# A change to a kernel

A Trainium2 kernel in Tile. Each change is traced through the code before it is run; then its result is given, and at the end why.

## The inputs

The reference program's inputs, by name, type and shape:

~~~text
L0_attn_x: float32 [8, 256, 128]
L0_attn_in_w: float32 [256, 128]
L0_attn_in_b: float32 [256]
L0_attn_conv_w: float32 [256, 1, 4]
L0_attn_conv_b: float32 [256]
L0_attn_xp_w: float32 [32, 256]
L0_attn_xp_b: float32 [32]
L0_attn_out_w: float32 [128, 16]
L0_attn_out_b: float32 [128]
L0_ffn_w1_w: float32 [512, 128]
L0_ffn_w1_s: float32 [512]
L0_ffn_w2_w: float32 [512, 128]
L0_ffn_w2_s: float32 [512]
L0_ffn_h1_w: float32 [512, 512]
L0_ffn_h1_s: float32 [512]
L0_ffn_h2_w: float32 [512, 512]
L0_ffn_h2_s: float32 [512]
L0_ffn_w3_w: float32 [128, 512]
L0_ffn_w3_s: float32 [128]
L1_attn_wq: float32 [128, 1024]
L1_attn_wk: float32 [128, 1024]
L1_attn_wv: float32 [128, 1024]
L1_attn_wo: float32 [1024, 128]
L1_attn_W1: float32 [16, 64, 64]
L1_attn_b1: float32 [16, 1, 64]
L1_attn_theta: float32 [16, 64, 1]
L1_attn_theta_bias: float32 [16, 1, 1]
L1_attn_alpha: float32 [64]
L1_attn_gamma: float32 [16, 1, 64]
L1_attn_beta: float32 [16, 1, 64]
L1_ffn_gate_w: float32 [8, 128]
L1_ffn_gate_b: float32 [8]
L1_ffn_w1: float32 [8, 128, 512]
L1_ffn_b1: float32 [8, 512]
L1_ffn_w2: float32 [8, 512, 128]
L1_ffn_b2: float32 [8, 128]
L1_ffn_sw1: float32 [128, 512]
L1_ffn_sb1: float32 [512]
L1_ffn_sw2: float32 [512, 128]
L1_ffn_sb2: float32 [128]
~~~

## The kernel

This version passes the check below. Parts that the changes do not touch are left out, as marked.

~~~python
from contextlib import ExitStack
import numpy as np
import concourse.bacc as bacc
import concourse.bass as bass
import concourse.tile as tile
from concourse import mybir
from concourse._compat import with_exitstack
from concourse.bass_utils import run_bass_kernel_spmd
from concourse.masks import make_identity
F32 = mybir.dt.float32
AF = mybir.ActivationFunctionType
ALU = mybir.AluOpType
AX = mybir.AxisListType
P = 128
B, S, D = 8, 256, 128
NS = 16
DI = 256
FF = 512
H, HD, K = 16, 64, 64
HH = H // 2
NCH = S // K
NBP = B // 2
HC = H * HD
E = 8
NE = E + 1
TB = NBP * P
NT = NCH * NBP
NJ = 2 * B * S // P + E - 1
GJ = 3
NG = NJ // GJ
CAP = B * S
NXG = E * CAP + (NJ - 2 * B * S // P) * P
SLOTS = (0, 2, 3, 5, 1, 4)
EARLY, ROUTE = 8, 5
FFN = ((0, 8), (1, 8), (2, 8), (3, 8), (4, 2))
SHARED = ((4, 4), (5, 4), (14, 2), (15, 4), (16, 2))
ROUTED = ((6, 4), (7, 6), (8, 6), (9, 6), (10, 6), (11, 6), (12, 6))
FETCHES = ((13, 8), (14, 8), (15, 8), (16, 8))
C_EW2, C_EB1, C_EB2 = FF, 2 * FF, 2 * FF + 4
NEW = C_EB2 + D
I32 = mybir.dt.int32
C_INB, C_CW, C_CB = 0, 2, 10
C_W1S, C_W2S, C_H1S, C_H2S = 12, 16, 20, 24
C_ALPHA, C_INVK = 28, 29
NCOL = C_INVK + 1
R_XPB, R_OUTB, R_GB = 0, 32, 160
NRA = 184
R_B1, R_BE = 0, HC
R_G, R_TH = 0, HC
@with_exitstack
def tile_two_layers(ctx: ExitStack, tc: tile.TileContext, t: dict, out: bass.AP):
    nc = tc.nc
    const = ctx.enter_context(tc.tile_pool(name="const", bufs=1))
    small = ctx.enter_context(tc.tile_pool(name="small", bufs=2))
    ps1 = ctx.enter_context(tc.tile_pool(name="ps1", bufs=4, space=bass.MemoryType.PSUM))
    ps2 = ctx.enter_context(tc.tile_pool(name="ps2", bufs=2, space=bass.MemoryType.PSUM))
    side = {}
    side_ctx = ExitStack()
    side["ffn"] = side_ctx.enter_context(tc.tile_pool(name="ffn", bufs=1, side="right"))
    def bank(name):
        return ps1.tile([P, 512], F32, tag="bank", name=name)
    def two_banks(name):
        return ps2.tile([P, 2, 512], F32, tag="two", name=name)
    def resident(name, shape):
        return const.tile(shape, F32, tag=name, name=name)
    def resident_i(name, shape):
        return const.tile(shape, I32, tag=name, name=name)
    def load(name, shape, pool=const):
        sb = pool.tile(shape, F32, tag=name, name=name)
        nc.sync.dma_start(out=sb, in_=t[name])
        return sb
    ident = resident("ident", [P, P])
    make_identity(nc, ident)
    neg_half = resident("neg_half", [P, H])
    nc.gpsimd.memset(neg_half, -0.5)
    block_ones = resident("block_ones", [P, P])
    nc.gpsimd.memset(block_ones, 0.0)
    nc.gpsimd.memset(block_ones[0:64, 0:64], 1.0)
    nc.gpsimd.memset(block_ones[64:128, 64:128], 1.0)
    earlier = resident("earlier", [P, P])
    nc.gpsimd.memset(earlier, 1.0)
    nc.gpsimd.affine_select(
        out=earlier, in_=earlier, compare_op=ALU.is_gt, fill=0.0, base=0, pattern=[[1, P]],
        channel_multiplier=-1,
    )
    all_ones = resident("all_ones", [P, P])
    nc.gpsimd.memset(all_ones, 1.0)
    restart = resident("restart", [P, E, NBP])
    nc.gpsimd.memset(restart, 1.0)
    nc.gpsimd.memset(restart[:, :, 0:1], 0.0)
    rank = resident("rank", [P, E])
    room = resident("room", [P, E])
    free = resident("free", [P, E])
    for e in range(E):
        nc.gpsimd.memset(rank[:, e : e + 1], float(E - e))
        nc.gpsimd.memset(room[:, e : e + 1], float(e * CAP))
        nc.gpsimd.memset(free[:, e : e + 1], float(e * CAP))
    x1 = [resident(f"x1_{n}", [P, NBP, D]) for n in range(NCH)]
    xnT = [resident(f"xnT_{n}", [P, NBP, P]) for n in range(NCH)]
    xg_dram = tc.dram_tile([NXG, D], F32, name="xg_dram")
    yg_dram = tc.dram_tile([NJ * P, D], F32, name="yg_dram")
    turn = []
    def transfer(**what):
        ins = nc.gpsimd.indirect_dma_start(**what).ins
        tc.add_manual_dep(
            ins, turn[0].name,
            mybir.DependencyInfo(mybir.DependencyClass.NoSync, mybir.DependencyReason.DATA),
            reason="in turn",
        )
        return ins
    def rsqrt(dst, src, scale, eps, width):
        v = small.tile([P, H], F32, tag="rs_v", name="rs_v")
        nc.gpsimd.tensor_scalar(v[:, :width], src, scale, eps, ALU.mult, ALU.add)
        turn[:] = [nc.gpsimd.tensor_tensor(dst, v[:, :width], neg_half[:, :width], ALU.pow).ins]
    pending = []
    def later(f):
        pending.append(f)
    def flush():
        now, pending[:] = pending[:], []
        for f in now:
            f()
    def flush_all():
        while pending:
            flush()
    def ln_stats(src):
        st = small.tile([P, NBP, 6], F32, tag="ln_st", name="ln_st")
        mv = small.tile([P, NBP, 2], F32, tag="ln_mv", name="ln_mv")
        for i in range(NBP):
            nc.vector.bn_stats(st[:, i, :], src[:, i, :])
            nc.vector.bn_aggr(mv[:, i, :], st[:, i, :])
        rstd = small.tile([P, NBP], F32, tag="ln_r", name="ln_r")
        rsqrt(rstd, mv[:, :, 1], 1.0, 1e-5, NBP)
        return mv, rstd
    def ln_apply_T(src, stats, xn, dstT):
        mv, rstd = stats
        pt = bank("ln_pt").rearrange("p (i q) -> p i q", i=NBP)
        for i in range(NBP):
            nc.vector.tensor_scalar(
                xn[:, i, :], src[:, i, :], mv[:, i, 0:1], rstd[:, i : i + 1], ALU.subtract, ALU.mult
            )
            nc.tensor.transpose(pt[:, i, :], xn[:, i, :], ident)
        nc.scalar.copy(dstT, pt)
    ffn = side["ffn"]
    nc.sync.dma_start(out=x1[0], in_=t["x"][0])
    cols = load("cols", [P, NCOL])
    w1 = load("w1", [P, FF], ffn)
    w2 = load("w2", [P, FF], ffn)
    rows_a = resident("rows_a", [P, NRA])
    nc.sync.dma_start(out=rows_a, in_=t["rows_a"].partition_broadcast(P))
    slot = resident_i("slot", [P, NT, 2])
    slot_f = resident("slot_f", [P, NT, 2])
    wgt = resident("wgt", [P, NT, 2])
    eta = resident("eta", [P, NCH, NBP, H])
    te = resident("te", [P, 1])
    kc = resident("kc", [P, D])
    gw = resident("gw", [P, E + H])
    ready = []
    def scatter(tt, k, rows):
        ins = transfer(
            out=xg_dram,
            out_offset=bass.IndirectOffsetOnAxis(ap=slot[:, tt, k : k + 1], axis=0),
            in_=rows,
            in_offset=None,
        )
        tc.declare_no_dep(ins, group="scatter", reason="distinct rows")
        tc.add_to_no_dep_group("scatter", ins)
    def ffn_steps(n):
        s = {}
        def first(m):
            if m == 0:
                s["g"] = ffn.tile([P, 4, TB], F32, tag="g", name="g", bufs=2)
            ms = slice(m * P, (m + 1) * P)
            p1 = bank("p1")
            nc.tensor.matmul(p1, lhsT=w1[:, ms], rhs=xnT[n], start=True, stop=True)
            p2 = bank("p2")
            nc.tensor.matmul(p2, lhsT=w2[:, ms], rhs=xnT[n], start=True, stop=True)
            gs = ffn.tile([P, TB], F32, tag="gs", name="gs", bufs=2)
            nc.scalar.activation(gs, p1, AF.Silu, scale=cols[:, C_W1S + m : C_W1S + m + 1])
            later(
                lambda: nc.vector.scalar_tensor_tensor(
                    s["g"][:, m, :], p2, cols[:, C_W2S + m : C_W2S + m + 1], gs, ALU.mult, ALU.mult
                )
            )
        def hidden(w, c, src, dst, m):
            if m == 0:
                s[dst] = ffn.tile([P, 4, TB], F32, tag="g", name=dst, bufs=2)
            pm = bank("pm")
            for k in range(4):
                nc.tensor.matmul(
                    pm, lhsT=w[:, k, m * P : (m + 1) * P], rhs=s[src][:, k, :],
                    start=(k == 0), stop=(k == 3),
                )
            nc.scalar.activation(s[dst][:, m, :], pm, AF.Gelu, scale=cols[:, c + m : c + m + 1])
        def mix(half):
            if half == 0:
                s["po"] = bank("po0")
                nc.tensor.matmul(
                    s["po"], lhsT=ysp[:, n].rearrange("p x k -> p (x k)"),
                    rhs=out_w.rearrange("p b d -> p (b d)"), start=True, stop=False,
                )
            for bp in (2 * half, 2 * half + 1):
                for k in range(4):
                    nc.tensor.matmul(
                        s["po"][:, bp * D : (bp + 1) * D], lhsT=s["g2"][:, k, bp * P : (bp + 1) * P],
                        rhs=w3[:, k, :], start=False, stop=(bp == NBP - 1 and k == 3),
                    )
            if half == 1:
                later(residual)
        def residual():
            nc.vector.tensor_tensor(
                x1[n], x1[n], s["po"].rearrange("p (b d) -> p b d", b=NBP), ALU.add
            )
            s["stats"] = ln_stats(x1[n])
            later(norm)
        def norm():
            s["xn"] = const.tile([P, NBP, D], F32, tag="xn1", name="xn1")
            ln_apply_T(x1[n], s["stats"], s["xn"], xnT[n])
            nc.gpsimd.tensor_tensor(x1[n], x1[n], kc[:, None, :].to_broadcast([P, NBP, D]), ALU.add)
            later(gates)
        def gates():
            s["pg"] = bank("pg")[:, : NBP * (E + H)].rearrange("p (b c) -> p b c", b=NBP)
            for bp in range(NBP):
                nc.tensor.matmul(s["pg"][:, bp, :], lhsT=xnT[n][:, bp, :], rhs=gw, start=True, stop=True)
            later(scores)
        def scores():
            sg = small.tile([P, NBP, E + H], F32, tag="sg", name="sg")
            nc.vector.tensor_tensor(
                sg, s["pg"], rows_a[:, None, R_GB : R_GB + E + H].to_broadcast([P, NBP, E + H]), ALU.add
            )
            nc.scalar.activation(sg, sg, AF.Sigmoid)
            later(lambda: rates(sg))
        def rates(sg):
            nc.vector.tensor_scalar(eta[:, n], sg[:, :, E : E + H], te, None, ALU.mult)
            s["s"] = sg[:, :, 0:E]
            work = const.tile([P, 7, NBP * E], F32, tag="rt", name="rt")
            s["w"] = [work[:, i, :] for i in range(7)]
            choose(0)
            later(lambda: choose(1))
        def t_e(ap):
            return ap.rearrange("p (t e) -> p t e", e=E)
        def e_t(ap):
            return ap.rearrange("p (e t) -> p e t", e=E)
        mine = slice(n * NBP, (n + 1) * NBP)
        def choose(k):
            shape = [P, NBP, E]
            left = t_e(s["w"][2]) if k else s["s"]
            m = wgt[:, mine, k]
            nc.vector.tensor_reduce(m, left, AX.X, ALU.max)
            eq = t_e(s["w"][k])
            nc.vector.tensor_tensor(eq, left, m.unsqueeze(2).to_broadcast(shape), ALU.is_equal)
            nc.vector.tensor_tensor(eq, eq, rank[:, None, :].to_broadcast(shape), ALU.mult)
            mr = small.tile([P, NBP], F32, tag="tk_mr", name="tk_mr")
            nc.vector.tensor_reduce(mr, eq, AX.X, ALU.max)
            nc.vector.tensor_tensor(eq, eq, mr.unsqueeze(2).to_broadcast(shape), ALU.is_equal)
            if k == 0:
                nc.vector.scalar_tensor_tensor(t_e(s["w"][2]), eq, -4.0, s["s"], ALU.mult, ALU.add)
            else:
                sel = s["w"][3]
                nc.vector.tensor_tensor(sel, s["w"][0], s["w"][1], ALU.add)
                s["pn"] = bank("pn")[:, : 2 * NBP * E].rearrange("p (a c) -> p a c", a=2)
                nc.tensor.matmul(s["pn"][:, 0, :], lhsT=all_ones, rhs=sel, start=True, stop=True)
                nc.tensor.matmul(s["pn"][:, 1, :], lhsT=earlier, rhs=sel, start=True, stop=True)
                later(find_slots)
        def find_slots():
# ... lines 265 to 288 left out
    with tc.tile_pool(name="l0", bufs=1) as l0, tc.tile_pool(name="l0b", bufs=2) as l0b:
# ... lines 290 to 293 left out
        xp_w = l0.tile([P, 2, 2 * NS + 1], F32, tag="xp_w", name="xp_w")
# ... lines 295 to 299 left out
        rows_g = l0.tile([P, 2 * HC], F32, tag="rows_g", name="rows_g")
        nc.sync.dma_start(out=rows_g, in_=t["rows_g"].partition_broadcast(P))
        w3 = load("w3", [P, 4, D], ffn)
        w3s = l0.tile([P, D], F32, tag="w3s", name="w3s")
        nc.sync.dma_start(out=w3s, in_=t["w3s"].partition_broadcast(P))
        out_w = ffn.tile([P, NBP, D], F32, tag="out_w", name="out_w")
# ... lines 306 to 310 left out
        wv = load("wv", [P, HC])
        rows_b = resident("rows_b", [P, 2 * HC])
        nc.sync.dma_start(out=rows_b, in_=t["rows_b"].partition_broadcast(P))
        W0 = load("W1", [P, HH, HD])
# ... lines 315 to 320 left out
        zeros = l0.tile([P, D], F32, tag="zeros", name="zeros")
# ... lines 322 to 326 left out
        def layernorm0(n):
            xn = l0b.tile([P, NBP, D], F32, tag="ln_xn", name="ln_xn")
            ln_apply_T(x1[n], ln_stats(x1[n]), xn, xnT[n])
            nc.gpsimd.tensor_tensor(
                x1[n], x1[n], rows_a[:, None, R_OUTB : R_OUTB + D].to_broadcast([P, NBP, D]), ALU.add
            )
# ... lines 333 to 340 left out
        for half in range(2):
            hp = l0b.tile([P, B, S + 3], F32, tag="hp", name="hp")
# ... lines 343 to 354 left out
            hc = l0.tile([P, B, S], F32, tag=f"hc_{half}", name=f"hc_{half}")
# ... lines 356 to 372 left out
        abT = l0.tile([P, 2, 2, P], F32, tag="abT", name="abT")
        for j in range(2):
# ... lines 375 to 381 left out
            xp = l0b.tile([P, B, 2 * NS], F32, tag="xp", name="xp")
# ... lines 383 to 386 left out
            ab = l0b.tile([P, 2, 2, NBP, NS], F32, tag="ab", name="ab")
            by_parity = "p (bp par) s -> p par bp s"
            ea = l0b.tile([P, B, NS], F32, tag="ea", name="ea")
# ... lines 390 to 399 left out
        ys = l0.tile([P, S], F32, tag="ys", name="ys")
# ... lines 401 to 404 left out
        ysp = ffn.tile([P, NCH, 2, K], F32, tag="ysp", name="ysp")
# ... lines 406 to 419 left out
        beta = rows_b[:, R_BE : R_BE + HC].rearrange("p (h d) -> p h d", h=H)
# ... lines 421 to 426 left out
        for src, groups in ((W0, HH), (B0, H)):
            m = small.tile([P, H], F32, tag="cmean", name="cmean")[:, :groups]
# ... lines 429 to 434 left out
        for hp in range(HH):
# ... lines 436 to 440 left out
        bpad = l0.tile([P, HH, P], F32, tag="bpad", name="bpad")
        nc.gpsimd.tensor_copy(bpad, headT[:, 1, :].unsqueeze(2).to_broadcast([P, HH, P]))
        pf2 = bank("pf2")[:, 0:D]
        for hp in range(HH):
# ... lines 445 to 459 left out
    l1 = ctx.enter_context(tc.tile_pool(name="l1", bufs=1, reuse_waits="tile"))
    l1b = ctx.enter_context(tc.tile_pool(name="l1b", bufs=2, reuse_waits="tile"))
    def open_moe():
        side_ctx.close()
        side["moe"] = ctx.enter_context(tc.tile_pool(name="moe", bufs=2, side="right", reuse_waits="tile"))
    wrow = resident_i("wrow", [P, NJ])
    xrow = resident_i("xrow", [P, NJ])
    yslot = resident_i("yslot", [P, NT, 2])
    def routing_steps():
        r = {}
        def work(name):
            return side["moe"].tile([P, NEW], F32, tag="ew", name=name, bufs=4)
# ... lines 472 to 480 left out
            r["tiles"] = w[:, 100 : 100 + E]
# ... lines 482 to 487 left out
            n_tiles, last, past = r["tiles"], r["last"], r["past"]
# ... lines 489 to 493 left out
            nc.vector.tensor_reduce(n_tiles, r["full"], AX.X, ALU.add)
# ... lines 495 to 503 left out
        def rows():
            past, first, row = r["past"], r["first"], r["row"]
            nc.vector.tensor_tensor(
                past, past, r["tiles"][:, None, :].to_broadcast([P, NJ, E]), ALU.mult
            )
            nc.vector.tensor_reduce(first, past, AX.X, ALU.add)
            nc.vector.tensor_tensor(first, r["count"], first, ALU.subtract)
            nc.vector.tensor_scalar(first, first, float(P), None, ALU.mult)
            nc.vector.scalar_tensor_tensor(first, row, float(CAP // P), first, ALU.mult, ALU.add)
            nc.vector.tensor_copy(xrow, first)
        def results():
            step = r["last"][:, 0 : E - 1]
            nc.vector.tensor_scalar(step, r["tiles"][:, 0 : E - 1], float(P), -float(CAP), ALU.mult, ALU.add)
# ... lines 517 to 529 left out
        def weights():
            tot = small.tile([P, NT], F32, tag="tk_tot", name="tk_tot")
            nc.vector.tensor_tensor(tot, wgt[:, :, 0], wgt[:, :, 1], ALU.add)
            nc.vector.tensor_scalar(tot, tot, 1e-6, None, ALU.add)
            nc.vector.reciprocal(tot, tot)
            nc.vector.tensor_tensor(wgt, wgt, tot.unsqueeze(2).to_broadcast([P, NT, 2]), ALU.mult)
        return [constants, tiles, rows, results, weights]
    def shared_steps(n, half):
        held = {}
        pairs = slice(2 * half, 2 * half + 2)
        def first():
            held["hid"] = side["moe"].tile([P, 4, 2 * P], F32, tag="hid", name="hid", bufs=1)
            for i in range(2):
                pm = bank("pm1").rearrange("p (m q) -> p m q", m=2)
                for j in range(2):
                    m = 2 * i + j
                    nc.tensor.matmul(
                        pm[:, j, :], lhsT=shared_w[:, m * P : (m + 1) * P], rhs=xnT[n][:, pairs, :],
                        start=True, stop=True,
                    )
                for j in range(2):
                    m = 2 * i + j
                    nc.scalar.activation(
                        held["hid"][:, m, :], pm[:, j, :], AF.Gelu,
                        bias=shared_w[:, C_EB1 + m : C_EB1 + m + 1],
                    )
        def second():
            py = bank("py")[:, : 2 * D]
            for i in range(2):
                for m in range(4):
                    nc.tensor.matmul(
                        py[:, i * D : (i + 1) * D], lhsT=held["hid"][:, m, i * P : (i + 1) * P],
                        rhs=shared_w[:, C_EW2 + m * D : C_EW2 + (m + 1) * D],
                        start=(m == 0), stop=(m == 3),
                    )
            x = x1[n][:, pairs, :]
            nc.vector.scalar_tensor_tensor(
                x, py.rearrange("p (b d) -> p b d", b=2), 0.1, x, ALU.mult, ALU.add
            )
        return [first, second]
    ew, xg, xgT, hidden, ysum, unsummed, unstored = {}, {}, {}, {}, {}, [], []
    def expert_weights(j):
        if j < NJ:
            w = side["moe"].tile([P, NEW], F32, tag="ew", name=f"ew_{j}", bufs=4)
            r = nc.sync.value_load(wrow[0:1, j : j + 1], min_val=0, max_val=E * P)
            nc.sync.dma_start(out=w, in_=t["moe_w"][bass.ds(r, P), :])
            ew[j] = w
    def routed_tokens(g):
        if g < NG:
            xg[g] = side["moe"].tile([P, GJ, D], F32, tag="xg", name="xg", bufs=3)
            for i in range(GJ):
                j = g * GJ + i
                r = nc.sync.value_load(xrow[0:1, j : j + 1], min_val=0, max_val=NXG - P)
                nc.sync.dma_start(out=xg[g][:, i, :], in_=xg_dram[bass.ds(r, P), :])
    def routed_tokens_T(g):
        if g < NG:
            pt = bank("pxg")[:, : GJ * P].rearrange("p (j q) -> p j q", j=GJ)
            src = xg.pop(g)
            for j in range(GJ):
                nc.tensor.transpose(pt[:, j, :], src[:, j, :], ident)
            xgT[g] = side["moe"].tile([P, GJ, P], F32, tag="xgT", name="xgT")
            nc.vector.tensor_copy(xgT[g], pt)
    def routed_first(j):
        w = ew[j]
        ph = bank("phd")
        hid = side["moe"].tile([P, 4, P], F32, tag="rhid", name="rhid")
        for m in range(4):
            ms = slice(m * P, (m + 1) * P)
            nc.tensor.matmul(
                ph[:, ms], lhsT=w[:, ms], rhs=xgT[j // GJ][:, j % GJ, :], start=True, stop=True
            )
        for m in range(4):
            ms = slice(m * P, (m + 1) * P)
            nc.scalar.activation(
                hid[:, m, :], ph[:, ms], AF.Gelu, bias=w[:, C_EB1 + m : C_EB1 + m + 1]
            )
        hidden[j] = hid
    def routed_second(j):
        w = ew[j]
        hid = hidden.pop(j)
        py = bank("pyr")[:, :D]
        for m in range(4):
            nc.tensor.matmul(
                py, lhsT=hid[:, m, :], rhs=w[:, C_EW2 + m * D : C_EW2 + (m + 1) * D],
                start=(m == 0), stop=(m == 3),
            )
        unsummed.append((j, py))
    def routed_sums():
        for j, py in unsummed:
            g, i = divmod(j, GJ)
            if i == 0:
                ysum[g] = side["moe"].tile([P, GJ, D], F32, tag="ys", name="ys")
            nc.vector.tensor_tensor(ysum[g][:, i, :], py, ew.pop(j)[:, C_EB2:NEW], ALU.add)
            if i == GJ - 1:
                unstored.append(g)
        unsummed.clear()
    def store_results():
        while unstored:
            g = unstored.pop()
            nc.sync.dma_start(
                out=yg_dram[g * GJ * P : (g + 1) * GJ * P, :].rearrange("(j p) d -> p j d", p=P),
                in_=ysum.pop(g),
            )
    def load_first_tiles():
        routed_tokens(0)
        for j in range(3):
            expert_weights(j)
        routed_tokens(1)
    def routed_step(j):
        if j == 0:
            routed_tokens_T(0)
            routed_first(0)
        if j % GJ == 0:
            routed_tokens(j // GJ + 2)
        store_results()
        routed_sums()
        expert_weights(j + 3)
        if j % GJ == 1:
            routed_tokens_T(j // GJ + 1)
        if j + 1 < NJ:
            routed_first(j + 1)
        if j < NJ:
            routed_second(j)
        if j == NJ:
            store_results()
    fetched = []
    def fetch(tt, k):
        y = side["moe"].tile([P, D], F32, tag="yc", name="yc", bufs=6)
        transfer(
            out=y, out_offset=None, in_=yg_dram,
            in_offset=bass.IndirectOffsetOnAxis(ap=yslot[:, tt, k : k + 1], axis=0),
        )
        fetched.append((tt, k, y))
    def add_fetched(keep):
        while len(fetched) > keep:
            tt, k, y = fetched.pop(0)
            n, bp = divmod(tt, NBP)
            nc.vector.scalar_tensor_tensor(
                x1[n][:, bp, :], y, wgt[:, tt, k : k + 1], x1[n][:, bp, :], ALU.mult, ALU.add
            )
    Wst = [l1.tile([P, 2, HH, HD], F32, tag=f"W_{bp}", name=f"W_{bp}") for bp in range(NBP)]
    Bst = [l1.tile([P, H, HD], F32, tag=f"B_{bp}", name=f"B_{bp}") for bp in range(NBP)]
    def heads(ap):
        return ap.rearrange("p (h d) -> p h d", h=H)
    def full(ap):
        return ap.rearrange("p a b -> p (a b)")
    def project(xT, w, name):
        pp = two_banks(name)
        for j in range(2):
            nc.tensor.matmul(pp[:, j, :], lhsT=xT, rhs=w[:, j * 512 : (j + 1) * 512], start=True, stop=True)
        return heads(full(pp))
    def transpose_pairs(src, name, bufs=2):
        pt = full(two_banks(f"p{name}")).rearrange("p (h q) -> p h q", h=HH)
        for hp in range(HH):
            nc.tensor.transpose(
                pt[:, hp, :], src[:, 2 * hp : 2 * hp + 2, :].rearrange("p a c -> p (a c)"), ident
            )
        dst = l1b.tile([P, HH, P], F32, tag=name, name=name, bufs=bufs)
        nc.scalar.copy(dst, pt)
        return dst
    queries = {}
    def query_pairs(c, h0):
        if c not in queries:
            queries[c] = l1b.tile([P, HH, 2 * P], F32, tag="xqT", name="xqT")
        n, half = divmod(c, 2)
        pq = full(two_banks("pq")).rearrange("p (h q) -> p h q", q=2 * P)
        for i in range(HH // 2):
            nc.tensor.matmul(
                pq[:, i, :], lhsT=wq[:, (h0 + i) * P : (h0 + i + 1) * P],
                rhs=xnT[n][:, 2 * half : 2 * half + 2, :], start=True, stop=True,
            )
        nc.scalar.copy(queries[c][:, h0 : h0 + HH // 2, :], pq)
    def apply_W(xT, t0, W, name):
        pz = two_banks(name)
        z4 = pz.rearrange("p a (h d) -> p a h d", h=HH)
        for hp in range(HH):
            for b in range(2):
                for a in range(2):
                    ra, rb = slice(a * 64, a * 64 + 64), slice(b * 64, b * 64 + 64)
                    nc.tensor.matmul(
                        z4[rb, a, hp, :], lhsT=xT[ra, hp, t0 + b * 64 : t0 + b * 64 + 64],
                        rhs=W[ra, hp, :] if W is W0 else W[ra, b, hp, :], start=True, stop=True,
                    )
        return z4
    def add_bias(dst, z4, bias):
        by_pair = "p (h a) d -> p h a d"
        nc.vector.tensor_tensor(
            dst.rearrange(by_pair, a=2), z4.rearrange("p a h d -> p h a d"),
            bias.rearrange(by_pair, a=2), ALU.add,
        )
    def per_head(ap):
        return ap.unsqueeze(2).to_broadcast([P, H, HD])
    def square(z):
        sq = l1b.tile([P, H, HD], F32, tag="scr", name="sq")
        nc.scalar.activation(sq, z, AF.Square)
        return sq
    def inverse_std(sq):
        v = small.tile([P, H], F32, tag="var", name="var")
        nc.vector.tensor_reduce(v, sq, AX.X, ALU.add)
        r = small.tile([P, H], F32, tag="rstd", name="rstd")
        rsqrt(r, v, 1.0 / HD, 1e-6, H)
        return r
    class Unit:
        def __init__(self, u):
            self.u = u
            self.n, self.bp = divmod(u, NBP)
        def old(self):
            return (W0, B0) if self.n == 0 else (Wst[self.bp], Bst[self.bp])
        def keys(self):
            self.xk = l1b.tile([P, H, HD], F32, tag="xk", name="xk", bufs=3)
            nc.scalar.copy(self.xk, project(xnT[self.n][:, self.bp, :], wk, "pk"))
        def keys_T(self):
            self.xkT = transpose_pairs(self.xk, "xkT", bufs=1)
        def queries(self):
            query_pairs(self.u // 2, HH // 2 * (self.u % 2))
        def target(self):
            self.t = l1b.tile([P, H, HD], F32, tag="u", name="u", bufs=1)
            nc.vector.tensor_tensor(
                self.t, beta, project(xnT[self.n][:, self.bp, :], wv, "pv"), ALU.subtract
            )
        def apply_keys(self):
            self.z4 = apply_W(self.xkT, 0, self.old()[0], "pz")
        def states(self):
            self.xh = l1b.tile([P, H, HD], F32, tag="xh", name="xh")
            add_bias(self.xh, self.z4, self.old()[1])
            self.sq = square(self.xh)
        def states_std(self):
            self.r = inverse_std(self.sq)
        def normalise(self):
            nc.vector.tensor_tensor(self.xh, self.xh, per_head(self.r), ALU.mult)
            self.er = small.tile([P, H], F32, tag="er", name="er")
            nc.vector.tensor_tensor(self.er, self.r, eta[:, self.n, self.bp, :], ALU.mult)
            self.g = l1b.tile([P, H, HD], F32, tag="gx", name="gx")
            nc.gpsimd.tensor_tensor(self.g, self.xh, gam2, ALU.mult)
            turn[:] = [nc.gpsimd.tensor_tensor(self.g, self.g, self.t, ALU.add).ins]
        def means(self):
            self.s1 = small.tile([P, H], F32, tag="s1", name="s1")
            nc.vector.tensor_reduce(self.s1, self.g, AX.X, ALU.add)
            scr = l1b.tile([P, H, HD], F32, tag="scr", name="scr")
            nc.vector.tensor_tensor(scr, self.g, self.xh, ALU.mult)
            self.s2 = small.tile([P, H], F32, tag="s2", name="s2")
            nc.vector.tensor_reduce(self.s2, scr, AX.X, ALU.add)
            nc.vector.tensor_scalar(self.s1, self.s1, 1.0 / HD, None, ALU.mult)
            nc.vector.tensor_scalar(self.s2, self.s2, 1.0 / HD, None, ALU.mult)
        def gradient(self):
            nc.vector.tensor_tensor(self.xh, self.xh, per_head(self.s2), ALU.mult)
            nc.vector.tensor_tensor(self.g, self.g, self.xh, ALU.subtract)
            nc.vector.tensor_tensor(self.g, self.g, per_head(self.s1), ALU.subtract)
            nc.vector.tensor_tensor(self.g, self.g, per_head(self.er), ALU.mult)
        def steps_of_W(self):
            g = self.g
            self.pw = two_banks("pw")
            w4 = self.pw.rearrange("p b (h d) -> p b h d", h=HH)
            for hp in range(HH):
                for a in range(2):
                    for b in range(2):
                        ra, rb = slice(a * 64, a * 64 + 64), slice(b * 64, b * 64 + 64)
                        nc.tensor.matmul(
                            w4[ra, b, hp, :], lhsT=self.xk[rb, 2 * hp + a, :], rhs=g[rb, 2 * hp + a, :],
                            start=True, stop=True,
                        )
            self.w4 = w4
            self.pb = two_banks("pb")
            for j in range(2):
                nc.tensor.matmul(
                    self.pb[:, j, :], lhsT=block_ones, rhs=full(g[:, j * HH : (j + 1) * HH, :]),
                    start=True, stop=True,
                )
        def update(self):
            W, b = self.old()
            if self.n == 0:
                W = W0[:, None].to_broadcast([P, 2, HH, HD])
            nc.vector.tensor_tensor(Wst[self.bp], W, self.w4, ALU.subtract)
            nc.vector.tensor_tensor(Bst[self.bp], b, heads(full(self.pb)), ALU.subtract)
        def apply_queries(self):
            self.z4 = apply_W(queries[self.u // 2], self.u % 2 * P, Wst[self.bp], "pzq")
        def outputs(self):
            self.o = l1b.tile([P, H, HD], F32, tag="o", name="o", bufs=1)
            add_bias(self.o, self.z4, Bst[self.bp])
            self.sq = square(self.o)
        def outputs_std(self):
            self.r = inverse_std(self.sq)
        def normalise_outputs(self):
            nc.vector.tensor_tensor(self.o, self.o, per_head(self.r), ALU.mult)
        def outputs_T(self):
            self.oT = transpose_pairs(self.o, "oT", bufs=1)
        def mix_heads(self):
            self.po = bank("po1")[:, :D]
            for hp in range(HH):
                nc.tensor.matmul(
                    self.po, lhsT=self.oT[:, hp, :], rhs=wo[:, hp, :], start=(hp == 0), stop=False
                )
            nc.tensor.matmul(
                self.po, lhsT=xnT[self.n][:, self.bp, :], rhs=wqo, start=False, stop=True
            )
        def residual(self):
            x = x1[self.n][:, self.bp, :]
            nc.vector.tensor_tensor(x, x, self.po, ALU.add)
    units = NCH * NBP
    fill = {u: [] for u in range(units + 2)}
    moves = {u: [] for u in range(units + 2)}
    steps = ffn1[EARLY:] + ffn_steps(2) + ffn_steps(3)
    for turn_u, k in FFN:
        fill[turn_u] += [steps.pop(0) for _ in range(k)]
    fill[ROUTE - 1] += [open_moe]
    route = routing_steps()
    shared = [step for n in range(NCH) for half in range(2) for step in shared_steps(n, half)]
    for turn_u, k in SHARED:
        fill[turn_u] += [shared.pop(0) for _ in range(k)]
    fill[ROUTE] += route
    routed = [lambda j=j: routed_step(j) for j in range(NJ + 1)]
    for turn_u, k in ROUTED:
        fill[turn_u] += [routed.pop(0) for _ in range(k)]
    fetches = [lambda tt=tt, k=k: fetch(tt, k) for tt in range(NT) for k in range(2)]
    for turn_u, k in FETCHES:
        moves[turn_u] += [fetches.pop(0) for _ in range(k)]
    ctx.enter_context(tc.manual_schedule(engines={mybir.EngineType.DVE}))
    live = {0: Unit(0)}
    live[0].keys()
    live[0].keys_T()
    live[0].queries()
    live[0].apply_keys()
    for u in range(units + 2):
        new = Unit(u + 1) if u + 1 < units else None
        if new:
            live[u + 1] = new
        z, g, o = live.get(u), live.get(u - 1), live.pop(u - 2, None)
        todo = fill[u]
        ready += moves[u]
        def transfers(k):
            add_fetched(3)
            for _ in range(min(k, len(ready))):
                ready.pop(0)()
        slots = [0] * len(SLOTS)
        for k in range(len(todo)):
            slots[SLOTS[k % len(SLOTS)]] += 1
        def filler():
            flush()
            for _ in range(slots.pop(0)):
                flush()
                todo.pop(0)()
        if z:
            z.states()
        if new:
            new.keys()
        if g:
            g.means()
        filler()
        if new:
            new.keys_T()
# ... lines 880 to 886 left out
        filler()
        if new:
            new.queries()
        if o:
            o.outputs_T()
        if g:
            g.gradient()
        filler()
        if o:
            o.mix_heads()
        if z:
            z.normalise()
        transfers(3)
# ... lines 900 to 915 left out
        transfers(2)
    while ready:
        transfers(3)
    add_fetched(0)
    for n in range(NCH):
        nc.sync.dma_start(out=out[n], in_=x1[n])
def _f(a):
    return np.ascontiguousarray(np.asarray(a))
def _by_tile(x):
    return _f(x.reshape(NBP, 2, NCH, K, D).transpose(2, 1, 3, 0, 4).reshape(NCH, P, NBP, D))
def _chunks(v):
    return v.reshape(-1, P).T
def _layouts(i):
    i = {k: np.asarray(v) for k, v in i.items()}
# ... lines 930 to 932 left out
    cols = np.concatenate(
        [
            _chunks(i[a + "in_b"]), conv_w, _chunks(i[a + "conv_b"]),
            _chunks(i[f + "w1_s"]), _chunks(i[f + "w2_s"]), _chunks(i[f + "h1_s"]), _chunks(i[f + "h2_s"]),
            np.tile(i[q + "alpha"], 2)[:, None], np.tile(inv_k, 2)[:, None],
        ],
        axis=1,
    )
    rows_a = np.concatenate(
        [i[a + "xp_b"], i[a + "out_b"], i[m + "gate_b"], i[q + "theta_bias"].reshape(-1)]
    )
    rows_b = np.concatenate([i[q + k].reshape(-1) for k in ("b1", "beta")])
    rows_g = np.concatenate([i[q + k].reshape(-1) for k in ("gamma", "theta")])
    def k_major(w):
        return w.reshape(-1, P, w.shape[-1]).transpose(1, 0, 2)
# ... lines 948 to 956 left out
        axis=2,
# ... lines 958 to 984 left out
def kernel(**inputs):
    arrays = _layouts(inputs)
    nc = bacc.Bacc("TRN2", target_bir_lowering=False, num_devices=1)
    t = {
        k: nc.dram_tensor(f"in_{k}", v.shape, mybir.dt.from_np(v.dtype), kind="ExternalInput").ap()
        for k, v in arrays.items()
    }
    out = nc.dram_tensor("out", (NCH, P, NBP, D), F32, kind="ExternalOutput").ap()
# ... lines 993 to 998 left out
~~~

## The check

Each version is built for the chip and then run in the instruction-level simulator with its race detector on. The run must end, and the outputs must be finite and agree with the reference within bounds. A version can fail by a data race, a semaphore race, a deadlock, NaN or inf, wrong values, a read of memory that it has not written, or a refusal by the build. The simulator fills memory that was never written with NaN and refuses most reads of bytes that still belong to an earlier tile. Tile gives a tile its slot at its first write; tiles of one tag take their slots in the order in which the code first writes them, while other ready work may be reordered; a deadlock over slots is found when the kernel is built.

## Change 1, to the kernel above

~~~diff
--- before.py
+++ after.py
@@ -31,6 +31,7 @@
 CAP = B * S
 NXG = E * CAP + (NJ - 2 * B * S // P) * P
 SLOTS = (0, 2, 3, 5, 1, 4)
+KEEP = 1
 EARLY, ROUTE = 8, 5
 FFN = ((0, 8), (1, 8), (2, 8), (3, 8), (4, 2))
 SHARED = ((4, 4), (5, 4), (14, 2), (15, 4), (16, 2))
@@ -83,6 +84,10 @@
         out=earlier, in_=earlier, compare_op=ALU.is_gt, fill=0.0, base=0, pattern=[[1, P]],
         channel_multiplier=-1,
     )
+    per_hd = resident("per_hd", [P, 2, H])
+    nc.gpsimd.memset(per_hd, 1.0 / HD)
+    minus_one = resident("minus_one", [P, 1])
+    nc.gpsimd.memset(minus_one, -1.0)
     all_ones = resident("all_ones", [P, P])
     nc.gpsimd.memset(all_ones, 1.0)
     restart = resident("restart", [P, E, NBP])
@@ -131,15 +136,18 @@
         rstd = small.tile([P, NBP], F32, tag="ln_r", name="ln_r")
         rsqrt(rstd, mv[:, :, 1], 1.0, 1e-5, NBP)
         return mv, rstd
+    def transpose_tokens(xn, dstT):
+        pt = bank("ln_pt").rearrange("p (i q) -> p i q", i=NBP)
+        for i in range(NBP):
+            nc.tensor.transpose(pt[:, i, :], xn[:, i, :], ident)
+        nc.scalar.copy(dstT, pt)
     def ln_apply_T(src, stats, xn, dstT):
         mv, rstd = stats
-        pt = bank("ln_pt").rearrange("p (i q) -> p i q", i=NBP)
         for i in range(NBP):
             nc.vector.tensor_scalar(
                 xn[:, i, :], src[:, i, :], mv[:, i, 0:1], rstd[:, i : i + 1], ALU.subtract, ALU.mult
             )
-            nc.tensor.transpose(pt[:, i, :], xn[:, i, :], ident)
-        nc.scalar.copy(dstT, pt)
+        transpose_tokens(xn, dstT)
     ffn = side["ffn"]
     nc.sync.dma_start(out=x1[0], in_=t["x"][0])
     cols = load("cols", [P, NCOL])
@@ -213,8 +221,12 @@
             s["stats"] = ln_stats(x1[n])
             later(norm)
         def norm():
-            s["xn"] = const.tile([P, NBP, D], F32, tag="xn1", name="xn1")
-            ln_apply_T(x1[n], s["stats"], s["xn"], xnT[n])
+            xn = s["xn"] = const.tile([P, NBP, D], F32, tag="xn1", name="xn1")
+            mv, rstd = s["stats"]
+            shape = [P, NBP, D]
+            nc.vector.tensor_tensor(xn, x1[n], mv[:, :, 0:1].to_broadcast(shape), ALU.subtract)
+            nc.vector.tensor_tensor(xn, xn, rstd.unsqueeze(2).to_broadcast(shape), ALU.mult)
+            transpose_tokens(xn, xnT[n])
             nc.gpsimd.tensor_tensor(x1[n], x1[n], kc[:, None, :].to_broadcast([P, NBP, D]), ALU.add)
             later(gates)
         def gates():
@@ -588,7 +600,7 @@
             for j in range(GJ):
                 nc.tensor.transpose(pt[:, j, :], src[:, j, :], ident)
             xgT[g] = side["moe"].tile([P, GJ, P], F32, tag="xgT", name="xgT")
-            nc.vector.tensor_copy(xgT[g], pt)
+            nc.scalar.copy(xgT[g], pt)
     def routed_first(j):
         w = ew[j]
         ph = bank("phd")
@@ -653,20 +665,25 @@
         if j == NJ:
             store_results()
     fetched = []
-    def fetch(tt, k):
-        y = side["moe"].tile([P, D], F32, tag="yc", name="yc", bufs=6)
+    def fetch(n, k, bp):
+        if bp == 0:
+            fetched.append((n, k, side["moe"].tile([P, NBP, D], F32, tag="yc", name="yc", bufs=3)))
+        y = fetched[-1][2]
         transfer(
-            out=y, out_offset=None, in_=yg_dram,
-            in_offset=bass.IndirectOffsetOnAxis(ap=yslot[:, tt, k : k + 1], axis=0),
+            out=y[:, bp, :], out_offset=None, in_=yg_dram,
+            in_offset=bass.IndirectOffsetOnAxis(
+                ap=yslot[:, n * NBP + bp, k : k + 1], axis=0
+            ),
         )
-        fetched.append((tt, k, y))
+        if bp == NBP - 1:
+            whole.append(fetched.pop())
+    whole = []
     def add_fetched(keep):
-        while len(fetched) > keep:
-            tt, k, y = fetched.pop(0)
-            n, bp = divmod(tt, NBP)
-            nc.vector.scalar_tensor_tensor(
-                x1[n][:, bp, :], y, wgt[:, tt, k : k + 1], x1[n][:, bp, :], ALU.mult, ALU.add
-            )
+        while len(whole) > keep:
+            n, k, y = whole.pop(0)
+            w = wgt[:, n * NBP : (n + 1) * NBP, k].unsqueeze(2).to_broadcast([P, NBP, D])
+            nc.vector.tensor_tensor(y, y, w, ALU.mult)
+            nc.vector.tensor_tensor(x1[n], x1[n], y, ALU.add)
     Wst = [l1.tile([P, 2, HH, HD], F32, tag=f"W_{bp}", name=f"W_{bp}") for bp in range(NBP)]
     Bst = [l1.tile([P, H, HD], F32, tag=f"B_{bp}", name=f"B_{bp}") for bp in range(NBP)]
     def heads(ap):
@@ -699,7 +716,7 @@
                 rhs=xnT[n][:, 2 * half : 2 * half + 2, :], start=True, stop=True,
             )
         nc.scalar.copy(queries[c][:, h0 : h0 + HH // 2, :], pq)
-    def apply_W(xT, t0, W, name):
+    def apply_W(xT, t0, W, name, stop=True):
         pz = two_banks(name)
         z4 = pz.rearrange("p a (h d) -> p a h d", h=HH)
         for hp in range(HH):
@@ -708,7 +725,7 @@
                     ra, rb = slice(a * 64, a * 64 + 64), slice(b * 64, b * 64 + 64)
                     nc.tensor.matmul(
                         z4[rb, a, hp, :], lhsT=xT[ra, hp, t0 + b * 64 : t0 + b * 64 + 64],
-                        rhs=W[ra, hp, :] if W is W0 else W[ra, b, hp, :], start=True, stop=True,
+                        rhs=W[ra, hp, :] if W is W0 else W[ra, b, hp, :], start=stop or hp == 0, stop=stop,
                     )
         return z4
     def add_bias(dst, z4, bias):
@@ -741,12 +758,15 @@
         def keys_T(self):
             self.xkT = transpose_pairs(self.xk, "xkT", bufs=1)
         def queries(self):
-            query_pairs(self.u // 2, HH // 2 * (self.u % 2))
+            if self.n < NCH - 1:
+                query_pairs(self.u // 2, HH // 2 * (self.u % 2))
+            elif self.u % 2 == 0:
+                query_pairs(self.u // 2, 0)
+                query_pairs(self.u // 2, HH // 2)
         def target(self):
             self.t = l1b.tile([P, H, HD], F32, tag="u", name="u", bufs=1)
-            nc.vector.tensor_tensor(
-                self.t, beta, project(xnT[self.n][:, self.bp, :], wv, "pv"), ALU.subtract
-            )
+            nc.scalar.copy(self.t, project(xnT[self.n][:, self.bp, :], wv, "pv"))
+            turn[:] = [nc.gpsimd.tensor_tensor(self.t, beta, self.t, ALU.subtract).ins]
         def apply_keys(self):
             self.z4 = apply_W(self.xkT, 0, self.old()[0], "pz")
         def states(self):
@@ -763,20 +783,38 @@
             nc.gpsimd.tensor_tensor(self.g, self.xh, gam2, ALU.mult)
             turn[:] = [nc.gpsimd.tensor_tensor(self.g, self.g, self.t, ALU.add).ins]
         def means(self):
-            self.s1 = small.tile([P, H], F32, tag="s1", name="s1")
+            s12 = small.tile([P, 2, H], F32, tag="s12", name="s12")
+            self.s1, self.s2 = s12[:, 0], s12[:, 1]
             nc.vector.tensor_reduce(self.s1, self.g, AX.X, ALU.add)
             scr = l1b.tile([P, H, HD], F32, tag="scr", name="scr")
             nc.vector.tensor_tensor(scr, self.g, self.xh, ALU.mult)
-            self.s2 = small.tile([P, H], F32, tag="s2", name="s2")
             nc.vector.tensor_reduce(self.s2, scr, AX.X, ALU.add)
-            nc.vector.tensor_scalar(self.s1, self.s1, 1.0 / HD, None, ALU.mult)
-            nc.vector.tensor_scalar(self.s2, self.s2, 1.0 / HD, None, ALU.mult)
+            nc.vector.tensor_tensor(s12, s12, per_hd, ALU.mult)
         def gradient(self):
             nc.vector.tensor_tensor(self.xh, self.xh, per_head(self.s2), ALU.mult)
             nc.vector.tensor_tensor(self.g, self.g, self.xh, ALU.subtract)
             nc.vector.tensor_tensor(self.g, self.g, per_head(self.s1), ALU.subtract)
             nc.vector.tensor_tensor(self.g, self.g, per_head(self.er), ALU.mult)
+        def cross(self):
+            if self.n < NCH - 1:
+                return
+            pa = two_banks("pa")
+            a4 = pa.rearrange("p a (h q) -> p a h q", h=HH)
+            q, t0 = queries[self.u // 2], self.u % 2 * P
+            for hp in range(HH):
+                for b in range(2):
+                    for a in range(2):
+                        ra, rb = slice(a * 64, a * 64 + 64), slice(b * 64, b * 64 + 64)
+                        nc.tensor.matmul(
+                            a4[rb, a, hp, :], lhsT=self.xkT[ra, hp, b * 64 : b * 64 + 64],
+                            rhs=q[ra, hp, t0 + b * 64 : t0 + b * 64 + 64], start=True, stop=True,
+                        )
+            at = side["moe"].tile([P, NEW], F32, tag="ew", name="at", bufs=4)[:, :HC]
+            nc.scalar.activation(at, full(pa), AF.Identity, bias=minus_one, scale=-1.0)
+            self.at = at.rearrange("p (a h q) -> p a h q", a=2, h=HH)
         def steps_of_W(self):
+            if self.n == NCH - 1:
+                return
             g = self.g
             self.pw = two_banks("pw")
             w4 = self.pw.rearrange("p b (h d) -> p b h d", h=HH)
@@ -796,13 +834,25 @@
                     start=True, stop=True,
                 )
         def update(self):
+            if self.n == NCH - 1:
+                return
             W, b = self.old()
             if self.n == 0:
                 W = W0[:, None].to_broadcast([P, 2, HH, HD])
             nc.vector.tensor_tensor(Wst[self.bp], W, self.w4, ALU.subtract)
             nc.vector.tensor_tensor(Bst[self.bp], b, heads(full(self.pb)), ALU.subtract)
         def apply_queries(self):
-            self.z4 = apply_W(queries[self.u // 2], self.u % 2 * P, Wst[self.bp], "pzq")
+            last = self.n == NCH - 1
+            self.z4 = apply_W(queries[self.u // 2], self.u % 2 * P, Wst[self.bp], "pzq", stop=not last)
+            if last:
+                for hp in range(HH):
+                    for a in range(2):
+                        for b in range(2):
+                            rb = slice(b * 64, b * 64 + 64)
+                            nc.tensor.matmul(
+                                self.z4[rb, a, hp, :], lhsT=self.at[rb, a, hp, :],
+                                rhs=self.g[rb, 2 * hp + a, :], start=False, stop=True,
+                            )
         def outputs(self):
             self.o = l1b.tile([P, H, HD], F32, tag="o", name="o", bufs=1)
             add_bias(self.o, self.z4, Bst[self.bp])
@@ -840,7 +890,10 @@
     routed = [lambda j=j: routed_step(j) for j in range(NJ + 1)]
     for turn_u, k in ROUTED:
         fill[turn_u] += [routed.pop(0) for _ in range(k)]
-    fetches = [lambda tt=tt, k=k: fetch(tt, k) for tt in range(NT) for k in range(2)]
+    fetches = [
+        lambda n=n, k=k, bp=bp: fetch(n, k, bp)
+        for n in range(NCH) for k in range(2) for bp in range(NBP)
+    ]
     for turn_u, k in FETCHES:
         moves[turn_u] += [fetches.pop(0) for _ in range(k)]
     ctx.enter_context(tc.manual_schedule(engines={mybir.EngineType.DVE}))
@@ -857,7 +910,7 @@
         todo = fill[u]
         ready += moves[u]
         def transfers(k):
-            add_fetched(3)
+            add_fetched(KEEP)
             for _ in range(min(k, len(ready))):
                 ready.pop(0)()
         slots = [0] * len(SLOTS)
@@ -870,6 +923,7 @@
                 todo.pop(0)()
         if z:
             z.states()
+            z.cross()
         if new:
             new.keys()
         if g:
~~~

### Trace

1. Hunks in order.
- `KEEP = 1`; new `const` tiles `per_hd` [P,2,16] and `minus_one` [P,1], set by GpSimd.
- `transpose_tokens` split from `ln_apply_T`; tag "bank".
- `norm`: two broadcast DVE ops into `xn1`, then `transpose_tokens`.
- `xgT` copy from PSUM moves to ScalarE.
- `fetch`/`add_fetched`: tag "yc" becomes [P,4,128], bufs 3; list `whole`.
- `apply_W`: `start=stop or hp == 0`, `stop=stop`; tag "two".
- `queries`: chunk 3 does both halves on even units; tag "xqT".
- `target`: ScalarE copy, GpSimd subtract; tag "u".
- `means`: one tile "s12".
- `cross`: PSUM `pa`, `at` in tag "ew", reads `xkT` and `queries`.
- `steps_of_W`, `update` skipped for n = 3; `apply_queries` adds an accumulation onto `pzq`.
- Fetch order, `add_fetched(KEEP)`, `z.cross()` in the loop.

2. Layer norm. `mv[:, :, 0:1]` [P,4,1] and `rstd` [P,4] broadcast to [P,4,128] give (x − mean)·rstd per pair, as before. The GpSimd add on `x1[n]` is traced after the read, so Tile orders it. Four transposes fill 512 fp32, one bank.

3. `xgT` and `target`. ScalarE may read PSUM. GpSimd reads only `self.t` and `beta`, both SBUF. `t = beta − proj` is unchanged. The new `turn[:]` only names a Pool instruction, and `normalise` sets it again before the next transfers.

4. `means`. Both reduces write `s12[:,0]` and `s12[:,1]`, all 32 columns, before the multiply by `per_hd` = 1/64.

5. Fetches. NT = 16, 32 fetches form 8 groups of 4; slot column `n*4 + bp` equals the old `tt`. Is "yc" short of slots? After `add_fetched(1)` at most one whole group is held and one is partial. Three transfers can finish the partial and open one more: three live, bufs = 3. The tile that slot held before has had its adds traced already. The tail `add_fetched(0)` empties `whole`. Space per partition: 3×2048 = 6144 against 6×512 = 3072 bytes; the total cannot be formed, since pools are partly left out.

6. `queries`. Units 12 to 15 have n = 3. `new.queries()` for unit 12 runs in turn 11 and writes heads 0:4 and 4:8 of `queries[6]`; unit 14 writes `queries[7]` in turn 13. `cross` of unit 12 runs in turn 12, of unit 14 in turn 14, so both find a whole tile. "xqT" has two slots: `queries[6]` takes the slot of `queries[4]`, last used by unit 9; `queries[7]` that of `queries[5]`, last used by unit 11. The call of `apply_queries` is left out, but `o.outputs_T()` in turns 11 and 13 already needs its results. In the passing code `queries[6]` was also first written by `new.queries()` in turn 11, and the second half adds no slot.

7. `cross` and `xkT` (bufs 1). `z.cross()` is traced before `new.keys_T()`, so `xkT` still holds unit u's keys. `a4` is [P,2,8,64]: a selects the bank, rb the partitions. Row tiles a = 0 and a = 1 write different banks, and all 1024 columns on all 128 partitions are written with `start=True, stop=True`. `at` = −(k·q) − 1; `Identity` is listed among the filler functions.

8. Slots of "ew" (bufs 4). NJ = 39; ROUTED sums to 40 steps, ending in turn 12 with j = 34..39. `shared_w` is made in lines left out. At `cross` in turn 12, step 33 has run: `ew[32]` popped, `ew[33..36]` traced, four live. `at` of unit 12 is the fifth write and needs the slot of `ew[33]`, freed by `routed_sums` in step 34. That DVE add needs `pyr` of j = 33, already traced in turn 11. DVE is in manual order: ahead of the add stand `z.states`, `g.means` and possibly `gradient`, none reading `at`. The other engines may reorder. `pa` holds one of two "two" slots until `at` is written; `pz` is freed by `states`. Then `ew[37]` takes the slot of `ew[34]`, `ew[38]` that of `ew[35]`. Step 34 falls in the first filler (SLOTS[0] = 0), before DVE ops that need further "two" tiles. No cycle shows in the printed lines.

9. Accumulation in `pzq`. NEW = 1156 ≥ 1024, so `at` fits. With `stop=False`, `start` is true only for hp = 0. The Trainium skill, "PSUM — Partial Sum Buffer", states that a first matmul clears the written bits over the whole bank on the quadrants it writes, and that a later one overwrites where clear and adds where set. At hp = 0 four matmuls run: (b0,a0) clears bank 0, quadrants 0-1; (b0,a1) bank 1, quadrants 0-1; (b1,a0) bank 0, quadrants 2-3; (b1,a1) bank 1, quadrants 2-3. Each region is cleared once. hp = 1..7 write columns 64hp.. with bits clear, so they overwrite and set them. The added matmuls then find every bit set, so by the bits alone they accumulate.

10. Row tiles of the added matmuls. The loop is hp, a, b with b innermost. `lhsT=self.at[rb, a, hp, :]` and `rhs=self.g[rb, ...]` start at partition 0 or 64, so b picks the row tile; the output `z4[rb, a, hp, :]` lies in bank a for both b. Consecutive matmuls (a0,b0) and (a0,b1) are different row tiles writing bank 0. Is that a collision? In `apply_W` and `steps_of_W` the row tile index also picks the bank; here it does not. The same page quotes the vendor that different row tiles cannot access one bank at the same time and software must synchronise them; the measured error is for one bank × quadrant. Here b = 0 writes quadrants 0-1 and b = 1 quadrants 2-3. Between loops: `apply_W` writes bank 1, partitions 0-63 from row tile 64 (hp 7, b0, a1), and the new loop writes bank 1, partitions 0-63 from row tile 0 at (hp 0, a1, b0). Bank 0, partitions 64-127: row tile 0 at (hp 7, b1, a0), then row tile 64 at (hp 0, a0, b1), three instructions later. That pair has the same bank and quadrants, different row tiles, and Tile gives two TensorE instructions queue order only. At hp 7 even the same columns are written from both row tiles. "TensorE: Matmul & The Clock Gate" states that matmuls on different row groups run concurrently, though starting and ending in order. No printed line puts a semaphore between them; the wait on `g` or `at` is no wait on the earlier matmul.

11. Arithmetic. q·(W − kᵀg) + (b − Σg) = qW + b + Σ_k(−k·q − 1)·g. `at` has keys on partitions, queries on columns; head 2hp + a matches. `Wst`, `Bst` hold the n = 2 state, written earlier. Values agree.

12. Weighing. Steps 2-8 and 11 close, and step 9 as far as the written bits go, with space and the "ew" slots resting partly on omitted lines. Step 10 leaves writes from two row tiles into one bank × quadrant of `pzq` ordered by queue alone, first at unit 12. The forecast is a PSUM bank conflict; a pass is the next likeliest, should a wait separate the two loops.

Verdict before the run: it fails with a data race (chance of passing: 40 in 100).

### Result

The version failed with a data race.

~~~text
PsumBankConflict: PSUM bank conflict (core 0): PE WRITE(pzq_5472) and the earlier PE WRITE(pzq_5472) both use PSUM bank 6, partitions 64-95, and nothing orders them: the earlier instruction is PE instruction #2524 and engine PE is only synchronized with PE instructions through #2484. PSUM collision: two Tensor Engine matmuls from different row tiles (stationary operands at SBUF partitions 0 and 64, tiling mode 64x64) write the same PSUM bank quadrant (partitions 64-127 and 64-127) without ordering. The PE array runs different row tiles of one tiling mode concurrently; on trn2 this is NRT error 1004 (PSUM_COLLISION) at 4 or more fp32 columns per matmul and silently wrong sums at 1-2 columns.
Prior Instruction I-5503 :  PE Matmult out=[dt.float32@pzq_5472_set+65984:[[1024, 64], [1, 64]]] in=[dt.float32@W_0_680_set+960:[[1024, 64], [1, 64]], dt.float32@xqT_4703_set+1856:[[2048, 64], [1, 64]]] start_tensor_calc=False stop_tensor_calc=False tile_size=(64, 64) tile_position=(0, 64) 
Current Instruction I-5506 :  PE Matmult out=[dt.float32@pzq_5472_set+65536:[[1024, 64], [1, 64]]] in=[dt.float32@gx_5189_set+65536:[[1024, 64], [1, 64]], dt.float32@at_5046_set+73984:[[1156, 64], [1, 64]]] start_tensor_calc=False stop_tensor_calc=True tile_size=(64, 64) tile_position=(64, 64) 
~~~

## Trying a fix

Step 10 found this fault: I-5503 is `apply_W` at hp 7, b 1, a 0 and I-5506 the added matmul at hp 0, a 0, b 1, row tiles 0 and 64, both in bank 6, partitions 64-127. The repair must give the second product its own PSUM tile.

~~~diff
--- before.py
+++ after.py
@@ -815,4 +815,14 @@
         def steps_of_W(self):
             if self.n == NCH - 1:
+                self.pb = two_banks("pg")
+                pg = heads(full(self.pb))
+                for hp in range(HH):
+                    for a in range(2):
+                        for b in range(2):
+                            rb = slice(b * 64, b * 64 + 64)
+                            nc.tensor.matmul(
+                                pg[rb, 2 * hp + a, :], lhsT=self.at[rb, a, hp, :],
+                                rhs=self.g[rb, 2 * hp + a, :], start=True, stop=True,
+                            )
                 return
             g = self.g
@@ -836,4 +846,5 @@
         def update(self):
             if self.n == NCH - 1:
+                nc.vector.tensor_tensor(Bst[self.bp], Bst[self.bp], heads(full(self.pb)), ALU.add)
                 return
             W, b = self.old()
@@ -843,15 +854,5 @@
             nc.vector.tensor_tensor(Bst[self.bp], b, heads(full(self.pb)), ALU.subtract)
         def apply_queries(self):
-            last = self.n == NCH - 1
-            self.z4 = apply_W(queries[self.u // 2], self.u % 2 * P, Wst[self.bp], "pzq", stop=not last)
-            if last:
-                for hp in range(HH):
-                    for a in range(2):
-                        for b in range(2):
-                            rb = slice(b * 64, b * 64 + 64)
-                            nc.tensor.matmul(
-                                self.z4[rb, a, hp, :], lhsT=self.at[rb, a, hp, :],
-                                rhs=self.g[rb, 2 * hp + a, :], start=False, stop=True,
-                            )
+            self.z4 = apply_W(queries[self.u // 2], self.u % 2 * P, Wst[self.bp], "pzq")
         def outputs(self):
             self.o = l1b.tile([P, H, HD], F32, tag="o", name="o", bufs=1)
~~~

In the new tile row tile 0 writes only partitions 0-63 and row tile 64 only 64-127, so no bank quadrant sees both; `pzq` again has one row tile per bank. The product joins `Bst`, which `outputs` adds. One tile of tag "two" stands where the original had `pw` and `pb`, likely at the same place in the left-out loop, so a deadlock is unlikely. Later steps of the last units remain untested by the stopped run. Chance of passing: 85 in 100.

The patched version passed the check.

The run confirms that a separate tile removes the conflict and that the values agree; the patched version was not run on a chip. It cures the fault. It gives up accumulating onto `pzq` and brings back one DVE add into `Bst` for the last units. "The repair must give the second product its own PSUM tile" is too strong: a semaphore wait between the two loops would also remove this bank conflict. "likely at the same place" guesses at left-out lines.

## Why change 1 failed

In `apply_W`, `a` picks both the row tile (`ra`) and the bank, so each bank sees one row tile; that protected the passing kernel. In the added loop `a` still picks the bank, but `b` picks the row tile, so bank 0 on partitions 64-127 and bank 1 on partitions 0-63 of `pzq`, which `apply_W` wrote from one row tile, could be written from the other with only queue order between them. The rule comes from the message and from the Trainium skill, "PSUM — Partial Sum Buffer": two row tiles may not write one bank × quadrant at once. The patched tile still takes two row tiles in one bank on different quadrants, and the vendor wording on that page forbids two row tiles in one bank at the same time. The measured error on that page is for one bank × quadrant, and the check let these pairs pass.

The trace in hindsight. Step 10 decided it: of the pairs it named, the one "three instructions later" is the one in the message. Step 10 holds.

Step 8 is wrong to put "possibly `gradient`" of turn 12 ahead of the add of step 34: the printed loop calls `g.gradient()` after the first filler, where step 34 runs. In step 6, 0:4 and 4:8 are pairs of heads, not heads.

Step 6 rested on the left-out call of `apply_queries`, step 8 on left-out lines for `shared_w` and the rest of the turn, and step 5 could not form a space total. The run of the change reached the simulator, so the build found neither a shortage of space nor a slot deadlock over "yc", "xqT" or "ew". Step 10's other pair, in bank 1 on partitions 0-63, goes too, since the added loop no longer writes `pzq`. Its same-bank, different-quadrant pairs remain in the patched version, now in the tile `pg`.

To carry over. When matmuls smaller than the array write one PSUM tile from different row tiles, whether they accumulate or not, work out for every loop that writes it which index picks the row tile and which picks the bank and quadrants. If one bank × quadrant gets two row tiles of one tiling mode, find a wait or an explicit drain between them or separate them, for example by giving each its own PSUM tile, since TensorE queue order does not serve.
